# A change to a kernel

A Trainium2 kernel in raw Bass. Each change is traced through the code before it is run; then its result is given, and at the end why.

## The inputs

The reference program's inputs, by name, type and shape:

~~~text
x: float32 [100000, 64]
src: int32 [25000]
dst: int32 [25000]
edge_attr_2: float32 [25000, 2]
edge_weight: float32 [25000]
L0_gnn_W1: float32 [192, 64]
L0_gnn_b1: float32 [64]
L0_gnn_g1: float32 [64]
L0_gnn_be1: float32 [64]
L0_gnn_W2: float32 [64, 64]
L0_gnn_b2: float32 [64]
L0_gnn_g2: float32 [64]
L0_gnn_be2: float32 [64]
L0_gnn_W3: float32 [64, 64]
L0_gnn_b3: float32 [64]
L0_gnn_g3: float32 [64]
L0_gnn_be3: float32 [64]
L0_gnn_W4: float32 [64, 64]
L0_gnn_b4: float32 [64]
L0_gnn_g4: float32 [64]
L0_gnn_be4: float32 [64]
L1_gnn_Wf1: float32 [130, 64]
L1_gnn_bf1: float32 [64]
L1_gnn_Ws1: float32 [130, 64]
L1_gnn_bs1: float32 [64]
L1_gnn_gamma1: float32 [64]
L1_gnn_beta1: float32 [64]
L1_gnn_Wf2: float32 [130, 64]
L1_gnn_bf2: float32 [64]
L1_gnn_Ws2: float32 [130, 64]
L1_gnn_bs2: float32 [64]
L1_gnn_gamma2: float32 [64]
L1_gnn_beta2: float32 [64]
~~~

## The kernel

This version passes the check below. Parts that the changes do not touch are left out, as marked.

~~~python
import concourse.bass as bass
from concourse import mybir
from contextlib import ExitStack
F32 = mybir.dt.float32
BF16 = mybir.dt.bfloat16
I32 = mybir.dt.int32
ALU = mybir.AluOpType
ACT = mybir.ActivationFunctionType
AX = mybir.AxisListType
N, E, D = 100000, 25000, 64
P = 125
PN = 128
MAIN = N // PN * PN
NCOL = N // PN + 1
ECOL = E // P
GC = 8
W = GC * D
GT = 4
EG = ECOL // GT
Q = 4
BW = Q * W
BLK = 32
NB = (NCOL + BLK - 1) // BLK
LASTC = NCOL - BLK * (NB - 1)
STREAM = [(NB + 1) // 2, NB // 2]
TURNS = STREAM[0] + 1
FIRST_SPARE = N + PN
AHEAD = 25
UC = 16
UW = UC * D
NU = (NCOL + UC - 1) // UC
KA, KB = 112, P - 112
ZC = 26
ZR = 31 * ZC
NT = 128 * ZR
EPS = 1e-5
LAYERS = 4
STEPS = 2 * LAYERS
MAGIC = float(0x5F3759DF)
def wait(eng, sem, value):
    if isinstance(value, int) and value <= 0:
        return
    eng.wait_ge(sem, value)
def past(n, k):
    return not isinstance(n, int) or n >= k
def exists(j, u):
    return not isinstance(j, int) or 0 <= j < STREAM[u]
def unit(k, j):
    k, j = (k, j) if k >= 0 else (k + STEPS, j - 1)
    return (k % 2, k // 2, j) if exists(j, k % 2) else None
def landed(k, m):
    return 16 * k + 16 + (16 if isinstance(m, int) and m == NB - 1 else 0)
def final(j, u):
    return 32 if isinstance(j, int) and 2 * j + u == NB - 1 else 16
def nth(l, j, q):
    return Q * LAYERS * j + Q * l + q + 1
class Steps:
    def __init__(self, eng, sem):
        self.eng, self.sem, self.base, self.start, self.count, self.per, self.groups = eng, sem, 0, 0, 0, 0, 0
        self.last = None
    def begin(self, n):
        if self.groups == 1:
            self.per = self.count
        self.groups += 1
        written_out = isinstance(n, int) and isinstance(self.last, int)
        self.last = n
        if isinstance(n, int) and n == 0:
            self.start = self.base
        elif written_out:
            self.start = self.start + self.count
        else:
            self.start = n * self.per + self.base
        self.count = 0
    def phase(self):
        self.base = self.start + self.count
        self.start, self.count, self.groups = self.base, 0, 0
    def __call__(self, ins):
        self.count += 1
        ins.then_inc(self.sem, 1)
        self.eng.wait_ge(self.sem, self.start + self.count)
def by_pairs(eng, total, body, ahead=1, first=2):
    for g in range(first):
        body(g, g % 2)
    end = 2 * ((total - ahead) // 2)
    with eng.Fori(first // 2, end // 2) as h:
        body(2 * h, 0)
        body(2 * h + 1, 1)
    for g in range(end, total):
        body(g, g % 2)
def one_behind(eng, total, front, back):
    def body(g, parity):
        front(g, parity)
        if past(g, 1):
            back(g - 1, 1 - parity)
    by_pairs(eng, total, body, first=4)
    back(total - 1, (total - 1) % 2)
def gnn_kernel(nc, x, src, dst, attr, ew, mlp, conv, out, y_tab, x1_tab, agg_tab):
    ctx = ExitStack()
    with ctx:
        def sb(name, shape, dt=F32):
            return ctx.enter_context(nc.sbuf_tensor(name, shape, dt))
        def sem(name):
            return ctx.enter_context(nc.semaphore(name))
        def main(t):
            return t[0:MAIN, :].rearrange("(p c) d -> p (c d)", p=PN)
        ident = sb("ident", [128, 128])
        ones = sb("ones", [128, 128])
# ... lines 108 to 116 left out
        w_cen = sb("w_cen", [128, 5, D])
        w_blk = sb("w_blk", [128, LAYERS, 128])
        b_raw = sb("b_raw", [3, LAYERS, D])
        b_sum = sb("b_sum", [3, LAYERS])
        b_mean = sb("b_mean", [3, LAYERS])
        b_cen = sb("b_cen", [3, LAYERS, D])
        b_part = sb("b_part", [3, 3, LAYERS, D], BF16)
        b_rest = sb("b_rest", [3, 2, LAYERS, D])
        b_sel = sb("b_sel", [3, 3, LAYERS, D])
        b_row = sb("b_row", [3, LAYERS, GC, D], BF16)
        gain = sb("gain", [128, LAYERS])
        shift = sb("shift", [128, LAYERS])
        w_fs = sb("w_fs", [128, 2, 128])
        w_at = sb("w_at", [3 * GT, 2, GT * 128])
# ... lines 131 to 157 left out
        def carve(name, n, width):
            views[name] = [area[:, at[0] + k * width:at[0] + (k + 1) * width] for k in range(n)]
            at[0] += n * width
# ... lines 161 to 193 left out
        psum = [ctx.enter_context(nc.psum_tensor(f"bank{k}", [128, 512], F32)) for k in range(8)]
# ... lines 195 to 206 left out
        S = {name: sem(name) for name in names}
        block = ctx.enter_context(nc.Block())
        def halves(eng, dst_ap, src_ap, done):
            eng.dma_start(dst_ap[0:KA], src_ap[0:KA]).then_inc(done, 16)
            eng.dma_start(dst_ap[KA:P], src_ap[KA:P]).then_inc(done, 16)
        def block_parts(tab, tile, m):
            lanes = min(PN, tab.shape[0] - MAIN)
            if m < NB - 1:
                return [(main(tab)[:, m * BW:(m + 1) * BW], tile)]
            w = (LASTC - 1) * D
            return [(main(tab)[:, m * BW:m * BW + w], tile[:, 0:w]),
                    (tab[MAIN:MAIN + lanes, :], tile[0:lanes, w:w + D])]
        def unit_parts(tab, tile, m):
            if not isinstance(m, int) or m < NU - 1:
                return [(main(tab)[:, bass.ds(m * UW, UW)], tile)]
            w = (LASTC - 1) * D
            return [(main(tab)[:, m * UW:m * UW + w], tile[:, 0:w]), (tab[MAIN:MAIN + PN, :], tile[:, w:w + D])]
        def load_block(eng, tile, tab, m, done):
            for there, here in block_parts(tab, tile, m):
                eng.dma_start(here, there).then_inc(done, 16)
        def store_block(eng, tab, tile, m, done):
            for there, here in block_parts(tab, tile, m):
                eng.dma_start(there, here).then_inc(done, 16)
        def b8(ap):
            return ap.unsqueeze(2).to_broadcast([ap.shape[0], ap.shape[1], D])
        def cols(ap):
            return ap.rearrange("p (c d) -> p c d", d=D)
        N_ZERO = 16 * ZC
        SETUP_POOL = 5
        N_LOADS_W = 1 + LAYERS * 3
        N_LOADS_CONV = 2 * (2 * (1 + 2 * GT) + 2)
# ... lines 238 to 242 left out
        D_PE = 20
# ... lines 244 to 247 left out
        def _(sp):
# ... lines 249 to 252 left out
            def load_w(dst_ap, src_ap):
                sp.dma_start(dst_ap, src_ap).then_inc(S["loads_g"], 16)
# ... lines 255 to 260 left out
            def load_conv(dst_ap, src_ap):
                sp.dma_start(dst_ap, src_ap).then_inc(S["loads_conv"], 16)
            def load_convs(i):
                c = conv[i]
                for h, (wn, bn) in enumerate((("Wf", "bf"), ("Ws", "bs"))):
                    load_conv(w_fs[:, i, h * D:(h + 1) * D], c[wn][0:128, :])
                    for k in range(GT):
                        to = slice(k * 128 + h * D, k * 128 + (h + 1) * D)
                        load_conv(w_at[3 * k:3 * k + 2, i, to], c[wn][128:130, :])
                        load_conv(w_at[3 * k + 2:3 * k + 3, i, to], c[bn].unsqueeze(0))
                for k, name in enumerate(("gamma", "beta")):
                    load_conv(bn_gb[:, i, k, :], c[name].unsqueeze(0).to_broadcast([128, D]))
# ... lines 273 to 281 left out
            def clear(tab, k, done):
                v = tab.rearrange("(p c) d -> p (c d)", p=128)
                w = ZR // ZC * D
                sp.dma_start(v[:, k * w:(k + 1) * w], zeros).then_inc(done, 16)
            def load_z(j, u):
                if j:
                    sp.wait_ge(S[f"m_zn{u}"], nth(0, j - 1, Q - 1))
                else:
                    sp.wait_ge(S["a_scattered"], 32 * ECOL)
                load_block(sp, y_in[u], y_tab, 2 * j + u, S[f"m_y{u}"])
            def load_x(j, u):
                if j >= 2:
                    sp.wait_ge(S[f"m_stored{u}"], 16 * (j - 1))
                load_block(sp, x_in[j % 2][u], x, 2 * j + u, S[f"m_x{u}{j % 2}"])
# ... lines 296 to 320 left out
                    def load_unit(m):
                        for name, tab, tiles in (("r_x", x1_tab, r_x), ("r_a", agg_tab[0], r_a)):
                            for there, here in unit_parts(tab, tiles[m % 2], m):
                                sp.dma_start(here, there).then_inc(S[f"{name}{m % 2}"], 16)
# ... lines 325 to 334 left out
            def load_last(m):
                if m >= 4:
                    sp.wait_ge(S["f_out"], Q * (m - 3))
                for tab, tiles in ((x1_tab, l_x1), (y_tab, l_r), (agg_tab[1], l_a2)):
                    load_block(sp, tiles[m % 4], tab, m, S[f"f_in{m % 4}"])
# ... lines 340 to 347 left out
            for b in range(2):
                sp.wait_ge(S[f"f_stored{b}"], 16 * STREAM[b] + (16 if (NB - 1) % 2 == b else 0))
        @block.gpsimd
        def _(pool):
# ... lines 352 to 362 left out
            g.iota(spare_i[:, :, :].rearrange("p e (h k) -> p e h k", k=2), pattern=[[2 * P, 2], [0, GT // 2], [P, 2]], base=FIRST_SPARE, channel_multiplier=1)\
                .then_inc(S["iota_done"], 1)
            def waits(*pairs):
                for sem_, x in pairs:
                    wait(pool, sem_, x)
                pool.sem_inc(S["pool_passed"], 1)
            def gather(tab, b, e, k, done):
                g.indirect_dma_start(
                    out=rows[:, b, k, e, :], out_offset=None, in_=tab[0:N, :],
                    in_offset=bass.IndirectOffsetOnAxis(ap=g_idx[:, b, e, k:k + 1], axis=0),
                    compute_op=ALU.bypass).then_inc(done, 16)
            def scatter(tab, b, e, k, done):
                g.indirect_dma_start(
                    out=tab[:, :], out_offset=bass.IndirectOffsetOnAxis(ap=s_idx[:, b, e, k:k + 1], axis=0),
                    in_=vals[:, b, k, e, :], in_offset=None, compute_op=ALU.add).then_inc(done, 16)
            def a_gather(t, e):
                n, k = t // GT, t % GT
                if k == 0 and e == 0 and n >= 2:
                    pool.wait_ge(S[f"a_rows{n % 2}"], 128 * (n // 2))
                g.indirect_dma_start(
                    out=area[0:P, (2 * t + e) * D:(2 * t + e + 1) * D], out_offset=None, in_=x[0:N, :],
                    in_offset=bass.IndirectOffsetOnAxis(ap=end_i[:, e, t:t + 1], axis=0),
                    compute_op=ALU.bypass).then_inc(S[f"a_rows{n % 2}"], 16)
            def a_scatter(t, e):
                g.indirect_dma_start(
                    out=y_tab[:, :], out_offset=bass.IndirectOffsetOnAxis(ap=to_i[:, e, t:t + 1], axis=0),
                    in_=vals[:, t // GT % 2, t % GT, e, :], in_offset=None, compute_op=ALU.add)\
                    .then_inc(S["a_scattered"], 16)
            pool.wait_ge(S["loads_ends"], 64)
# ... lines 392 to 396 left out
            for t in range(ECOL):
                if t % GT == 0:
                    pool.wait_ge(S["a_sidx"], t // GT + 1)
                if t % 2 == 0:
                    waits((S["a_vals"], t // 2 + 1), (S["a_scattered"], 32 * t))
                for e in range(2):
                    a_scatter(t, e)
# ... lines 404 to 406 left out
                for t_, e in ahead[left:upto]:
                    a_gather(t_, e)
                left = max(left, min(upto, len(ahead)))
            assert left == len(ahead)
            step = Steps(pool, S["pool_step"])
            def inv_std(st, done):
                total, var, t, y = (st[:, k, :] for k in range(4))
                def scaled(o, i_, m, c):
                    return g.tensor_scalar(out=o, in0=i_, scalar1=m, scalar2=c, op0=ALU.mult, op1=ALU.add)
                def times(o, x_, y_):
                    return g.tensor_tensor(out=o, in0=x_, in1=y_, op=ALU.mult)
                def held(ins):
                    step(ins)
                    pool.sem_inc(S["pool_passed"], 1)
                held(scaled(var, total, 1.0 / D, EPS))
                step(scaled(y.bitcast(I32), var.bitcast(I32), -0.5, MAGIC))
                step(times(t, y, y))
                held(times(t, t, var))
                step(scaled(total, t, 0.375, -1.25))
                held(times(total, total, t))
                step(g.tensor_scalar(out=total, in0=total, scalar1=1.875, scalar2=1.0, op0=ALU.add, op1=ALU.mult))
                step(times(y, y, total))
                step(times(t, y, y))
                held(times(t, t, var))
                step(scaled(t, t, -0.5, 1.5))
                times(y, y, t).then_inc(done, 1)
            def m_turn(j, jp):
                step.begin(j)
                for k in range(STEPS):
                    if unit(k, j):
                        u, l, _ = unit(k, j)
                        waits((S[f"m_zss{u}"], nth(l, j, Q - 1)),)
                        inv_std(m_stat[:, u, :, :], S[f"m_rstd{u}"])
            by_pairs(pool, TURNS, m_turn, ahead=3)
            step.phase()
            for u in range(2):
                pool.wait_ge(S[f"m_stored{u}"], 16 * STREAM[u] + (16 if (NB - 1) % 2 == u else 0))
            for i in range(2):
                tab = x1_tab if i == 0 else agg_tab[0]
                def c_gathers(n, b, k, tab=tab):
                    for e in range(2):
                        gather(tab, b, e, k, S[f"c_rows{b}"])
                base = i * EG
                if i:
                    pool.wait_ge(S["c_xc"], base)
                    pool.wait_ge(S["c_scattered"], 16 * ECOL)
                for n in range(2):
                    pool.wait_ge(S["c_idx"], base + n + 1)
                    for k in range(GT):
                        c_gathers(n, n, k)
                pool.wait_ge(S["agg_clear"], N_ZERO * 2)
                def c_group(n, b, i=i, base=base, c_gathers=c_gathers):
                    more = not isinstance(n, int) or n + 2 < EG
                    if more:
                        waits((S["c_idx"], base + n + 3), (S["c_xc"], base + n + 1))
                    for k in range(GT):
                        if more:
                            c_gathers(n + 2, b, k)
                        if past(n, 1):
                            c_scatter(n - 1, 1 - b, k)
                def c_scatter(n, b, k, i=i, base=base):
                    if k == 0:
                        waits((S["c_sidx"], base + n + 1), (S["c_vals"], base + n + 1))
                    if k % 2 == 0:
                        waits((S["c_scattered"], 16 * (GT * (base + n) + k)),)
                    scatter(agg_tab[i], b, 0, k, S["c_scattered"])
                by_pairs(pool, EG, c_group)
                for k in range(GT):
                    c_scatter(EG - 1, (EG - 1) % 2, k)
        def newton(step, var, y, t):
            v = nc.vector
            step(v.tensor_scalar(out=y.bitcast(I32), in0=var.bitcast(I32), scalar1=-0.5, scalar2=MAGIC,
                                 op0=ALU.mult, op1=ALU.add))
            for _ in range(3):
                step(v.scalar_tensor_tensor(out=t, in0=y, scalar=-0.5, in1=y, op0=ALU.mult, op1=ALU.mult))
                step(v.tensor_tensor(out=t, in0=t, in1=var, op=ALU.mult))
                step(v.scalar_tensor_tensor(out=y, in0=t, scalar=1.5, in1=y, op0=ALU.add, op1=ALU.mult))
        def pair(rows_b):
            return rows_b.rearrange("p k e d -> p (k e) d")
        @block.vector
        def _(dve):
# ... lines 488 to 495 left out
            def p_front(m):
                dve.wait_ge(S[f"p_x{m % 3}"], landed(m // 3, m))
                step(v.tensor_reduce(out=f_stat[:, 0, :], in_=cols(pre_x[m % 3]), axis=AX.X, op=ALU.add))
                step(v.tensor_scalar(out=f_stat[:, 0, :], in0=f_stat[:, 0, :], scalar1=1.0 / D, scalar2=None,
                                     op0=ALU.mult))
                v.tensor_tensor(out=cols(pre_x[m % 3]), in0=cols(pre_x[m % 3]), in1=b8(f_stat[:, 0, :]),
                                op=ALU.subtract).then_inc(S["p_xc"], 1)
            def p_back(m):
                dve.wait_ge(S["p_sq"], m + 1)
                v.tensor_reduce(out=f_stat[:, 2, :], in_=cols(pre_sq), axis=AX.X, op=ALU.add)\
                    .then_inc(S["p_ss"], 1)
                dve.wait_ge(S["p_ss"], m + 1)
                step(v.tensor_scalar(out=f_stat[:, 3, :], in0=f_stat[:, 2, :], scalar1=1.0 / D, scalar2=EPS,
                                     op0=ALU.mult, op1=ALU.add))
                newton(step, f_stat[:, 3, :], f_stat[:, 4, :], f_stat[:, 5, :])
                for q in range(Q):
                    part = cols(pre_x[m % 3][:, q * W:(q + 1) * W])
                    v.scalar_tensor_tensor(out=part, in0=part, scalar=0.0, in1=b8(f_stat[:, 4, q * GC:(q + 1) * GC]),
                                           op0=ALU.max, op1=ALU.mult).then_inc(S["p_nrm"], 1)
            p_front(0)
            dve.wait_ge(S["loads_w"], 16 * N_LOADS_W)
            step(v.tensor_reduce(out=w_sum[:, :], in_=w_raw[:, :, :], axis=AX.X, op=ALU.add))
            step(v.tensor_scalar(out=w_mean[:, :], in0=w_sum[:, :], scalar1=1.0 / D, scalar2=None, op0=ALU.mult))
            step(v.tensor_tensor(out=w_cen[:, :, :], in0=w_raw[:, :, :], in1=b8(w_mean[:, :]), op=ALU.subtract))
            dve.wait_ge(S["w_zero"], 3)
            step(v.tensor_copy(w_blk[0:D, :, 0:D], w_cen[0:D, 1:5, :]))
            step(v.tensor_copy(w_blk[D:128, :, D:128], w_cen[D:128, 1:5, :]))
            step(v.tensor_reduce(out=b_sum[:, :], in_=b_raw[:, :, :], axis=AX.X, op=ALU.add))
            step(v.tensor_scalar(out=b_mean[:, :], in0=b_sum[:, :], scalar1=1.0 / D, scalar2=None, op0=ALU.mult))
            step(v.tensor_tensor(out=b_cen[:, :, :], in0=b_raw[:, :, :], in1=b8(b_mean[:, :]), op=ALU.subtract))
            step(v.tensor_copy(b_part[:, 0], b_cen[:, :, :]))
# ... lines 527 to 529 left out
            step(v.tensor_copy(b_part[:, 2], b_rest[:, 1]))
            step(v.tensor_scalar(out=b_sel[:, 0], in0=b_part[:, 0], scalar1=ident[0:3, 0:1], scalar2=None,
                                 op0=ALU.mult))
            for k in (1, 2):
                step(v.scalar_tensor_tensor(out=b_sel[:, k], in0=b_part[:, k], scalar=ident[0:3, k:k + 1],
                                            in1=b_sel[:, k - 1], op0=ALU.mult, op1=ALU.add))
            for l in range(LAYERS):
                step(v.tensor_copy(b_row[:, l], b_sel[:, 2, l].unsqueeze(1).to_broadcast([3, GC, D])))
            v.tensor_copy(b_sum[0:1, 0:1], b_mean[0:1, 0:1]).then_inc(S["w_ready"], 1)
# ... lines 539 to 550 left out
            def a_group(n, b):
# ... lines 552 to 555 left out
                step(v.tensor_reduce(out=st[:, 0, :], in_=ends, axis=AX.X, op=ALU.add))
                step(v.tensor_scalar(out=st[:, 1, :], in0=st[:, 0, :], scalar1=1.0 / D, scalar2=None,
                                     op0=ALU.mult))
                v.tensor_tensor(out=cols(xc[:, b]), in0=ends, in1=b8(st[:, 1, :]),
# ... lines 560 to 579 left out
                        newton(step, st[:, 3, :], st[:, 4, :], st[:, 5, :])
                        step(v.tensor_tensor(out=st[:, 6, :].rearrange("p (k e) -> p k e", e=2),
                                             in0=st[:, 4, :].rearrange("p (k e) -> p k e", e=2),
                                             in1=ew_s[:, bass.ds(GT * n, GT)].unsqueeze(2)
                                             .to_broadcast([P, GT, 2]), op=ALU.mult))
                        wait(dve, S["a_t"], 2 * (n - 1))
                        v.scalar_tensor_tensor(out=pair(hw[:, b]), in0=cols(xc[:, b]), scalar=0.0,
                                               in1=b8(st[:, 6, :]), op0=ALU.max, op1=ALU.mult)\
                            .then_inc(S["a_hw"], 1)
                tmp = r_tmp[:, b]
                step(v.tensor_tensor(out=tmp[:, 0], in0=spare[:, :, :], in1=e_key[:, b], op=ALU.subtract))
                step(v.scalar_tensor_tensor(out=tmp[:, 1], in0=repeat[:, b], scalar=1.0, in1=tmp[:, 0],
                                            op0=ALU.min, op1=ALU.mult))
                v.tensor_tensor(out=to_i[:, :, bass.ds(GT * n, GT)], in0=tmp[:, 1], in1=e_key[:, b], op=ALU.add)\
                    .then_inc(S["a_sidx"], 1)
            by_pairs(dve, EG, a_group)
            step.phase()
            def reduce_sq(u, l, j, q):
                dve.wait_ge(S[f"m_zsq{u}"], nth(l, j, q))
                v.tensor_reduce(out=m_stat[:, u, 0, q * GC:(q + 1) * GC], in_=cols(z_sq[u][:, q * W:(q + 1) * W]),
                                axis=AX.X, op=ALU.add).then_inc(S[f"m_zss{u}"], 1)
            def scale(u, l, j, q):
                dve.wait_ge(S[f"m_rstd{u}"], LAYERS * j + l + 1)
                wait(dve, S[f"m_zt{u}"], nth(l, j, q) - Q)
                z = y_in[u][:, q * W:(q + 1) * W] if l == 0 else psum[4 * u + q][:, :]
                v.tensor_tensor(out=cols(z_nrm[u][:, q * W:(q + 1) * W]), in0=cols(z),
                                in1=b8(m_stat[:, u, 3, q * GC:(q + 1) * GC]), op=ALU.mult)\
                    .then_inc(S[f"m_zn{u}"], 1)
            def m_turn(j, jp):
                for k in range(STEPS):
                    u, l = k % 2, k // 2
                    if l == 0 and exists(j - 1, u):
                        for q in range(Q):
                            c = slice(q * W, (q + 1) * W)
                            dve.wait_ge(S[f"m_back{u}"], Q * (j - 1) + q + 1)
                            if q == 0:
                                dve.wait_ge(S[f"m_x{u}{1 - jp}"], 8 * j + 8 * jp - 16 + final(j - 1, u))
                            v.tensor_tensor(out=x_in[1 - jp][u][:, c], in0=psum[4 * u + q][:, :],
                                            in1=x_in[1 - jp][u][:, c], op=ALU.add).then_inc(S[f"m_out{u}"], 1)
                    this, before = unit(k, j), unit(k - 1, j)
                    for q in range(Q):
                        if this:
                            reduce_sq(*this, q)
                        if before:
                            scale(*before, q)
            by_pairs(dve, TURNS, m_turn, ahead=3)
            step.phase()
            def offset_row(i):
                row_step.begin(i)
                offs = bn_s[0:3, i, 1, :]
                part, rest, sel = t_part[:, :, i], t_rest[:, :, i], t_sel[:, :, i]
                row_step(v.tensor_copy(part[:, 0], offs))
                row_step(v.tensor_tensor(out=rest[:, 0], in0=offs, in1=part[:, 0], op=ALU.subtract))
                row_step(v.tensor_copy(part[:, 1], rest[:, 0]))
                row_step(v.tensor_tensor(out=rest[:, 1], in0=rest[:, 0], in1=part[:, 1], op=ALU.subtract))
                row_step(v.tensor_copy(part[:, 2], rest[:, 1]))
                row_step(v.tensor_scalar(out=sel[:, 0], in0=part[:, 0], scalar1=ident[0:3, 0:1], scalar2=None,
                                         op0=ALU.mult))
                for k in (1, 2):
                    row_step(v.scalar_tensor_tensor(out=sel[:, k], in0=part[:, k], scalar=ident[0:3, k:k + 1],
                                                    in1=sel[:, k - 1], op0=ALU.mult, op1=ALU.add))
                v.tensor_copy(t_row[:, i], sel[:, 2].unsqueeze(1).to_broadcast([3, GC, D])).then_inc(S["r_row"], 1)
            def f_result(m):
                for q in range(Q):
                    c = slice(q * W, (q + 1) * W)
                    dve.wait_ge(S["f_sum"], Q * m + q + 1)
                    if m >= 2:
                        dve.wait_ge(S[f"f_stored{m % 2}"], 16 * (m // 2))
                    v.scalar_tensor_tensor(out=blk[m % 2][:, c], in0=psum[4 * (m % 2) + q][:, :], scalar=0.0,
                                           in1=l_x1[m % 4][:, c], op0=ALU.max, op1=ALU.add).then_inc(S["f_out"], 1)
            for i in range(2):
# ... lines 651 to 653 left out
                def c_front(n, b, i=i, base=base):
# ... lines 655 to 658 left out
                    if i == 0:
                        step(v.tensor_reduce(out=st[:, 0, :], in_=pair(rows[:, b]), axis=AX.X, op=ALU.add))
                        step(v.tensor_scalar(out=st[:, 1, :], in0=st[:, 0, :], scalar1=1.0 / D, scalar2=None,
                                             op0=ALU.mult))
                        v.tensor_tensor(out=cols(xc[:, b]), in0=pair(rows[:, b]), in1=b8(st[:, 1, :]),
                                        op=ALU.subtract).then_inc(S["c_xc"], 1)
                    else:
                        v.tensor_tensor(out=cols(xc[:, b]), in0=pair(rows[:, b]),
                                        in1=bn_s[0:P, 0, 0, :].unsqueeze(1).to_broadcast([P, GC, D]),
# ... lines 668 to 676 left out
                    if i == 0:
# ... lines 678 to 684 left out
                        v.scalar_tensor_tensor(out=pair(hw[:, b]), in0=cols(xc[:, b]), scalar=0.0,
                                               in1=b8(st[:, 4, :]), op0=ALU.max, op1=ALU.mult)\
                            .then_inc(S["c_hw"], 1)
                    else:
                        dve.wait_ge(S["c_xc"], c + 1)
                        step(v.tensor_tensor(out=sq[:, b], in0=xc[:, b],
# ... lines 691 to 695 left out
                def c_back(n, b, base=base):
# ... lines 697 to 699 left out
                    z = psum[4 + b][0:P, :].rearrange("p (k w) -> p k w", w=128)
                    back(v.tensor_scalar(out=dve_e[:, 0], in0=act_e[:, 0], scalar1=1.0, scalar2=None,
                                         op0=ALU.add))
                    back(v.reciprocal(out=dve_e[:, 1], in_=dve_e[:, 0]))
# ... lines 704 to 731 left out
                def c_back_and_unit(n, b, c_back=c_back):
                    c_back(n, b)
                    if not isinstance(n, int) or n < NU:
                        if isinstance(n, int) and n == 0:
                            offset_row(0)
                        r_front(n, b)
# ... lines 738 to 762 left out
                step(v.tensor_tensor(out=bn_w[:, 4:6, :], in0=sums[:, :, 0, :], in1=sums[:, :, 1, :], op=ALU.add))
                step(v.tensor_scalar(out=bn_w[:, 4:6, :], in0=bn_w[:, 4:6, :], scalar1=1.0 / N, scalar2=None,
                                     op0=ALU.mult))
                step(v.tensor_tensor(out=bn_w[:, 6, :], in0=bn_w[:, 5, :], in1=bn_w[:, 5, :], op=ALU.mult))
# ... lines 767 to 777 left out
            for m in range(NB):
                dve.wait_ge(S[f"f_in{m % 4}"], 48 * (m // 4 + 1) + (48 if m == NB - 1 else 0))
                v.tensor_tensor(out=cols(l_a2[m % 4]), in0=cols(l_a2[m % 4]),
                                in1=bn_s[:, 1, 0, :].unsqueeze(1).to_broadcast([128, BLK, D]),
# ... lines 782 to 786 left out
        def _(act):
            a = nc.scalar
            step = Steps(act, S["act_step"])
            def load(dst_ap, src_ap):
                act.dma_start(dst_ap, src_ap).then_inc(S["loads_w"], 16)
                n_loads[0] += 1
            n_loads = [0]
            for l in range(LAYERS):
                w = mlp["W1"][128:192, :] if l == 0 else mlp[f"W{l + 1}"]
                for h in range(2):
                    load(w_raw[h * D:(h + 1) * D, 1 + l, :], w)
# ... lines 798 to 800 left out
            def copy(o, i_):
                return a.activation(o, i_, ACT.Copy)
            def group_of(table, n):
                return table[:, :, bass.ds(GT * n, GT)]
            def p_squares(m):
                act.wait_ge(S["p_xc"], m + 1)
                wait(act, S["p_ss"], m)
                a.activation(pre_sq, pre_x[m % 3], ACT.Square).then_inc(S["p_sq"], 1)
            def p_evict_t(m, q):
                act.wait_ge(S["p_xt"], Q * m + q + 1)
                wait(act, S["p_z"], Q * (m - 1) + q + 1)
                copy(pre_ht[:, q * W:(q + 1) * W], psum[q][:, :]).then_inc(S["p_ht"], 1)
            def p_evict_z(m, q):
                act.wait_ge(S["p_z"], Q * m + q + 1)
                wait(act, S["p_stored"], 16 * m)
                copy(pre_z[:, q * W:(q + 1) * W], psum[4 + q][:, :]).then_inc(S["p_ze"], 1)
# ... lines 817 to 826 left out
            act.wait_ge(S["p_ss"], NB)
            copy(e_key[:, 0], group_of(end_f, 0)).then_inc(S["key_ready"], 1)
            def a_group(n, b):
                act.wait_ge(S["a_xc"], n + 1)
                a.activation(sq[:, b], xc[:, b], ACT.Square).then_inc(S["a_sq"], 1)
                def keep_sums(h):
                    w = 2 * n + h
                    act.wait_ge(S["a_t"], w + 1)
                    wait(act, S["a_v"], w - 1)
                    copy(s_t[:, h, :], psum[2 + h][:, 0:4 * P]).then_inc(S["a_ts"], 1)
                def keep_values(h):
                    w = 2 * n + h
                    act.wait_ge(S["a_v"], w + 1)
                    wait(act, S["a_scattered"], 64 * (w - 3))
                    copy(vals[:, b, 2 * h:2 * h + 2].rearrange("p k e d -> p e k d"),
                         psum[4 + h][0:P, 0:4 * D].rearrange("p (e k d) -> p e k d", e=2, k=2))\
                        .then_inc(S["a_vals"], 1)
                keep_sums(0)
                if not isinstance(n, int) or n + 1 < EG:
                    wait(act, S["a_sidx"], n)
                    copy(e_key[:, 1 - b], group_of(end_f, n + 1)).then_inc(S["key_ready"], 1)
                keep_sums(1)
                keep_values(0)
                keep_values(1)
            by_pairs(act, EG, a_group, ahead=3)
            act.wait_ge(S["loads_g"], 16 * 4 * LAYERS)
            def m_turn(j, jp):
                for k in range(STEPS):
                    this, before = unit(k, j), unit(k - 1, j)
                    if this:
                        u, l, _ = this
                        for q in range(Q):
                            if l:
                                act.wait_ge(S[f"m_z{u}"], (LAYERS - 1) * Q * j + Q * (l - 1) + q + 1)
                                z = psum[4 * u + q][:, :]
                            else:
                                act.wait_ge(S[f"m_y{u}"], 16 * j + final(j, u))
                                z = y_in[u][:, q * W:(q + 1) * W]
                            wait(act, S[f"m_zss{u}"], nth(l, j, q) - Q)
                            a.activation(z_sq[u][:, q * W:(q + 1) * W], z, ACT.Square)\
                                .then_inc(S[f"m_zsq{u}"], 1)
                    if before:
                        u, l, jb = before
                        for q in range(Q):
                            act.wait_ge(S[f"m_zt{u}"], nth(l, jb, q))
                            a.activation(h_t[u][:, q * W:(q + 1) * W], psum[4 * u + q][:, :], ACT.Tanh,
                                         bias=shift[:, l:l + 1], scale=gain[:, l:l + 1]).then_inc(S[f"m_h{u}"], 1)
            by_pairs(act, TURNS, m_turn, ahead=3)
            for i in range(2):
                base = i * EG
                if i:
                    act.wait_ge(S["c_rows1"], EG * 64)
                    act.wait_ge(S["c_rows0"], EG * 64)
                for n in range(2):
                    copy(g_idx[:, n], group_of(end_i, n)).then_inc(S["c_idx"], 1)
                def c_slots(n, b, base=base):
                    c = n + base
                    wait(act, S["c_same"], c - 1)
                    copy(e_key[:, b], group_of(end_f, n)).then_inc(S["c_slots"], 1)
                    wait(act, S["c_att"], c - 1)
                    copy(e_at[:, b, :, 0:2], at_s[:, bass.ds(GT * n, GT), :]).then_inc(S["c_slots"], 1)
                c_slots(0, 0)
                act.wait_ge(S["c_rows0"], i * EG * 64 + 128)
                copy(g_idx[:, 0], group_of(end_i, 2)).then_inc(S["c_idx"], 1)
                def c_body(n, b, i=i, base=base, c_slots=c_slots):
                    c = n + base
                    if i == 0:
                        act.wait_ge(S["c_xc"], c + 1)
                        a.activation(sq[:, b], xc[:, b], ACT.Square).then_inc(S["c_sq"], 1)
                    act.wait_ge(S["c_att"], c + 1)
                    copy(at_t[:, b, :], psum[6][0:3 * GT, 384:384 + P]).then_inc(S["c_atc"], 1)
                    if not isinstance(n, int) or n + 1 < EG:
                        c_slots(n + 1, 1 - b)
                    if past(n, 1):
# ... lines 901 to 903 left out
                    a.activation(zt[:, 0:Q * P], psum[2][:, 0:Q * P], ACT.Relu).then_inc(S["c_zt"], 1)
                    if i and past(n, 1) and (not isinstance(n, int) or n - 1 < NU):
                        r_squares(n - 1, 1 - b)
                    if i == 0:
                        act.wait_ge(S["c_hw"], c + 1)
                        copy(h_keep[0:P, bass.ds(n * W, W)], hw[:, b].rearrange("p k e d -> p (k e d)"))\
                            .then_inc(S["c_keep"], 1)
                    if not isinstance(n, int) or n + 3 < EG:
                        act.wait_ge(S[f"c_rows{1 - b}"], i * EG * 64 + (n + b) * 64 + 128)
                        copy(g_idx[:, 1 - b], group_of(end_i, n + 3)).then_inc(S["c_idx"], 1)
                    if past(n, 1):
                        c_results(n - 1, 1 - b)
                    if i and past(n, 2):
                        r_results(n - 2, b)
                def r_squares(m, b):
                    act.wait_ge(S["r_xc"], m + 1)
                    wait(act, S["r_ss"], m)
                    a.activation(r_sq, r_x[b], ACT.Square).then_inc(S["r_sq"], 1)
                def r_results(m, b):
                    for q in range(2):
                        act.wait_ge(S["r_sum"], 2 * m + q + 1)
                        wait(act, S["r_stored"], 16 * m)
                        a.activation(r_o[:, q * W:(q + 1) * W], psum[1 + 2 * q][:, :], ACT.Relu)\
                            .then_inc(S["r_out"], 1)
                def c_messages(n, b, base=base):
                    c = n + base
                    step.begin(n)
                    act.wait_ge(S["c_z"], c + 1)
                    wait(act, S["c_msg"], c)
                    z = psum[4 + b][0:P, :].rearrange("p (k w) -> p k w", w=128)
                    step(a.activation(act_e[:, 1], z[:, :, D:], ACT.Abs))
                    step(a.activation(act_e[:, 2], act_e[:, 1], ACT.Exp, scale=-1.0))
                    a.activation(act_e[:, 3], act_e[:, 2], ACT.Ln, bias=ones[0:P, 0:1])
                    a.activation(act_e[:, 0], z[:, :, 0:D], ACT.Exp, scale=-1.0).then_inc(S["c_act"], 1)
                def c_results(n, b, base=base):
                    c = n + base
                    wait(act, S["c_scattered"], 16 * GT * (c - 1))
                    copy(s_idx[:, b, 0], to_i[:, 0, bass.ds(GT * n, GT)]).then_inc(S["c_sidx"], 1)
                    act.wait_ge(S["c_v"], GT * (c + 1))
                    copy(vals[:, b, :, 0, :], psum[6][0:P, 0:GT * D].rearrange("p (k d) -> p k d", d=D))\
                        .then_inc(S["c_vals"], 1)
                by_pairs(act, EG, c_body, ahead=3, first=4)
                c_messages(EG - 1, (EG - 1) % 2)
                c_results(EG - 1, (EG - 1) % 2)
# ... lines 948 to 957 left out
        def _(pe):
# ... lines 959 to 962 left out
            def key_row(b, e, k, bank, at_c):
                return t_.matmul(bank[0:P, at_c:at_c + P], e_key[:, b, e, k:k + 1].to_broadcast([P, P]), idp,
                                 start=True, stop=True)
            def a_keys(n, b, h):
                wait(pe, S["a_same"], 2 * n + h - 1)
                for c in range(4):
                    last = key_row(b, c // 2, 2 * h + c % 2, psum[h], c * P)
                last.then_inc(S["a_r"], 1)
            def four(bank, source, q):
                for a in range(Q):
                    last = t_.transpose(bank[:, a * 128:(a + 1) * 128],
                                        source[:, q * W + a * 128:q * W + (a + 1) * 128], ident[:, :])
                return last
            def layer(bank, source, l, q):
                t_.matmul(bank[:, :], ones3[:, :], b_row[:, l].rearrange("p c d -> p (c d)"), start=True, stop=False)
                for a in range(Q):
                    last = t_.matmul(bank[:, a * 128:(a + 1) * 128],
                                     source[:, q * W + a * 128:q * W + (a + 1) * 128], w_blk[:, l, :],
                                     start=False, stop=(a == Q - 1))
                return last
            for m in range(NB):
                for q in range(Q + 1):
# ... lines 985 to 995 left out
            def a_group(n, b):
                a_keys(n, b, 1)
                pe.wait_ge(S["a_hw"], n + 1)
                def target_sums(h):
                    w = 2 * n + h
                    pe.wait_ge(S["a_same"], w + 1)
                    wait(pe, S["a_ts"], w - 1)
                    for e in range(2):
                        for k in range(2):
                            last = t_.matmul(psum[2 + h][e * D:(e + 1) * D, 0:4 * P], hw[:, b, 2 * h + k, 1 - e, :],
                                             a_same[h][:, 2 * e + k, :], start=k == 0, stop=k == 1)
                    last.then_inc(S["a_t"], 1)
                def times_w1(h):
                    w = 2 * n + h
                    pe.wait_ge(S["a_ts"], w + 1)
                    wait(pe, S["a_vals"], w - 1)
                    for c in range(4):
                        last = t_.matmul(psum[4 + h][0:P, c * D:(c + 1) * D], s_t[:, h, c * P:(c + 1) * P],
                                         w_cen[:, 0, :], start=True, stop=True)
                    last.then_inc(S["a_v"], 1)
                target_sums(0)
                target_sums(1)
                times_w1(0)
                if not isinstance(n, int) or n + 1 < EG:
                    pe.wait_ge(S["key_ready"], n + 2)
                    a_keys(n + 1, 1 - b, 0)
                times_w1(1)
            by_pairs(pe, EG, a_group)
            pe.wait_ge(S["a_scattered"], 32 * ECOL)
            def m_turn(j, jp):
                for k in range(STEPS):
                    u, l = k % 2, k // 2
                    bank = psum[4 * u:4 * u + 4]
                    if l == 0 and exists(j - 1, u):
                        for q in range(Q):
                            pe.wait_ge(S[f"m_h{u}"], nth(LAYERS - 1, j - 1, q))
                            four(bank[q], h_t[u], q).then_inc(S[f"m_back{u}"], 1)
                    if l and exists(j, u):
                        for q in range(Q):
                            pe.wait_ge(S[f"m_h{u}"], nth(l - 1, j, q))
                            layer(bank[q], h_t[u], l, q).then_inc(S[f"m_z{u}"], 1)
                    before = unit(k - 1, j)
                    if before:
                        ub, lb, jb = before
                        for q in range(Q):
                            pe.wait_ge(S[f"m_zn{ub}"], nth(lb, jb, q))
                            if lb == 0 and past(jb, 1):
                                pe.wait_ge(S[f"m_out{ub}"], Q * (jb - 1) + q + 1)
                            four(psum[4 * ub + q], z_nrm[ub], q).then_inc(S[f"m_zt{ub}"], 1)
            by_pairs(pe, TURNS, m_turn, ahead=3)
            for i in range(2):
                base = i * EG
                if i == 0:
                    pe.wait_ge(S["loads_conv"], 16 * N_LOADS_CONV)
                    for u in range(2):
                        pe.wait_ge(S[f"m_out{u}"], STREAM[u] * Q)
                else:
                    pe.wait_ge(S["bn_done"], 1)
                def c_keys(n, b, base=base):
                    wait(pe, S["c_same"], n + base)
                    for k in range(GT):
                        last = key_row(b, 0, k, psum[0], k * P)
                    last.then_inc(S["c_r"], 1)
                pe.wait_ge(S["c_slots"], 2 * base + 2)
                c_keys(0, 0)
                def r_sums(m, b, q):
                    bank, part = psum[1 + 2 * q], slice(q * W, (q + 1) * W)
                    if q == 0:
                        pe.wait_ge(S["r_row"], 1)
                        pe.wait_ge(S["r_p"], m + 1)
                        pe.wait_ge(S["r_h"], m + 1)
                    wait(pe, S["r_out"], 2 * (m - 1) + q + 1 if past(m, 1) else 0)
                    t_.matmul(bank[:, :], ones3[:, :], t_row[:, 0].rearrange("p c d -> p (c d)"),
                              start=True, stop=False)
                    t_.matmul(bank[:, :], ident[:, :], r_a[b][:, part], start=False, stop=False)
                    t_.matmul(bank[:, :], ident[:, :], r_x[b][:, part], start=False, stop=True)\
                        .then_inc(S["r_sum"], 1)
                def c_front(n, b, i=i, base=base, c_keys=c_keys):
# ... lines 1074 to 1080 left out
                    for k in range(GT):
                        last = t_.transpose(psum[2][:, k * P:(k + 1) * P],
                                            hw[:, b, k].rearrange("p e d -> p (e d)"), idp)
                    last.then_inc(S["c_ht"], 1)
                    if i and past(n, 2):
                        r_sums(n - 2, b, 0)
                    pe.wait_ge(S["c_atc"], c + 1)
# ... lines 1088 to 1090 left out
                    for k in range(GT):
                        last = t_.matmul(psum[4 + b][0:P, k * 128:(k + 1) * 128], zt[:, k * P:(k + 1) * P],
                                         w_fs[:, i, :], start=False, stop=(k == GT - 1))
                    last.then_inc(S["c_z"], 1)
                    if i and past(n, 2):
                        r_sums(n - 2, b, 1)
                    if not isinstance(n, int) or n + 1 < EG:
                        pe.wait_ge(S["c_slots"], 2 * c + 4)
                        c_keys(n + 1, 1 - b)
                def c_back(n, b, base=base):
# ... lines 1101 to 1103 left out
                    for h in range(2):
                        t_.matmul(psum[7][:, 0:1], flat[:, h * 128:(h + 1) * 128], ones[0:P, 0:1],
                                  start=not past(n, 1) and h == 0,
                                  stop=isinstance(n, int) and n == EG - 1 and h == 1)
                    wait(pe, S["c_vals"], c)
                    pe.wait_ge(S["c_same"], c + 1)
                    for k in range(GT):
                        for j in range(2):
                            last = t_.matmul(psum[6][0:P, k * D:(k + 1) * D],
                                             same[:, b, k // 2 * 2 + j, k % 2 * P:(k % 2 + 1) * P],
                                             msg[:, b, k // 2 * 2 + j, :], start=j == 0, stop=j == 1)
                        last.then_inc(S["c_v"], 1)
                one_behind(pe, EG, c_front, c_back)
                pe.wait_ge(S["c_same"], EG * (i + 1))
# ... lines 1118 to 1122 left out
                for m in range(NB):
                    pe.wait_ge(S[f"d_in{m % 4}"], d_loads[i][m])
                    pairs = (D_PE if m < NB - 1 else LASTC) // 2
                    for j in range(pairs):
                        pair_ = d_slot[m % 4][:, j * 128:(j + 1) * 128]
                        last = t_.matmul(psum[0][:, 0:128], pair_, pair_, start=m == 0 and j == 0,
                                         stop=m == NB - 1 and j == pairs - 1)
                    last.then_inc(S["d_used"], 1)
                pe.wait_ge(S["bn_ready"], 2 * (i + 1))
                pe.wait_ge(S["d_red"], i + 1)
                t_.matmul(psum[1][:, 0:128], ones[:, :], bn_x[:, 0], start=True, stop=False)
                t_.matmul(psum[1][:, 0:D], ones[:, :], bn_w[:, 9, :], start=False, stop=True)
                last = t_.matmul(psum[1][:, 128:256], ones[:, :], bn_x[:, 1], start=True, stop=True)
                last.then_inc(S["bn_sum"], 1)
            pe.wait_ge(S["r_row"], 2)
            for m in range(NB):
                pe.wait_ge(S[f"f_in{m % 4}"], 48 * (m // 4 + 1) + (48 if m == NB - 1 else 0))
                for q in range(Q):
                    bank, part = psum[4 * (m % 2) + q], slice(q * W, (q + 1) * W)
# ... lines 1142 to 1148 left out
_MLP = [f"{n}{l}" for l in range(1, 5) for n in ("W", "b", "g", "be")]
_CONV = ["Wf", "bf", "Ws", "bs", "gamma", "beta"]
def kernel(**inputs):
# ... lines 1152 to 1156 left out
    for name, value in inputs.items():
        a = np.ascontiguousarray(value)
        arrays[f"in_{name}"] = a
        aps[name] = nc.dram_tensor(f"in_{name}", a.shape, mybir.dt.from_np(a.dtype), kind="ExternalInput").ap()
    out = nc.dram_tensor("out", (N, D), F32, kind="ExternalOutput").ap()
    tables = [nc.dram_tensor(name, (NT, D), F32).ap() for name in ("y_tab", "x1_tab", "agg1_tab", "agg2_tab")]
# ... lines 1163 to 1169 left out
~~~

## The check

Each version is built for the chip and then run in the instruction-level simulator with its race detector on. The run must end, and the outputs must be finite and agree with the reference within bounds. A version can fail by a data race, a semaphore race, a deadlock, NaN or inf, wrong values, a read of memory that it has not written, or a refusal by the build. The simulator fills memory that was never written with NaN and refuses most reads of bytes that still belong to an earlier tile.

## Change 1, to the kernel above

~~~diff
--- before.py
+++ after.py
@@ -45,9 +45,15 @@
     return not isinstance(n, int) or n >= k
 def exists(j, u):
     return not isinstance(j, int) or 0 <= j < STREAM[u]
+def due(k, j):
+    k, j = (k, j) if k >= 0 else (k + STEPS, j - 1)
+    l = k // 2
+    if k % 2 == 0:
+        return 0, l, j
+    return 1, (l + 2) % LAYERS, j - 1 if l < 2 else j
 def unit(k, j):
-    k, j = (k, j) if k >= 0 else (k + STEPS, j - 1)
-    return (k % 2, k // 2, j) if exists(j, k % 2) else None
+    u, l, jb = due(k, j)
+    return (u, l, jb) if exists(jb, u) else None
 def landed(k, m):
     return 16 * k + 16 + (16 if isinstance(m, int) and m == NB - 1 else 0)
 def final(j, u):
@@ -56,24 +62,23 @@
     return Q * LAYERS * j + Q * l + q + 1
 class Steps:
     def __init__(self, eng, sem):
-        self.eng, self.sem, self.base, self.start, self.count, self.per, self.groups = eng, sem, 0, 0, 0, 0, 0
-        self.last = None
+        self.eng, self.sem, self.base, self.start, self.count = eng, sem, 0, 0, 0
+        self.last, self.loop = None, None
     def begin(self, n):
-        if self.groups == 1:
-            self.per = self.count
-        self.groups += 1
-        written_out = isinstance(n, int) and isinstance(self.last, int)
-        self.last = n
         if isinstance(n, int) and n == 0:
-            self.start = self.base
-        elif written_out:
+            self.start, self.loop = self.base, None
+        elif isinstance(n, int) and isinstance(self.last, int):
             self.start = self.start + self.count
         else:
-            self.start = n * self.per + self.base
+            if self.loop is None:
+                self.loop = self.last + 1, self.start + self.count, self.count
+            first, start, per = self.loop
+            self.start = (n - first) * per + start
+        self.last = n
         self.count = 0
     def phase(self):
         self.base = self.start + self.count
-        self.start, self.count, self.groups = self.base, 0, 0
+        self.start, self.count = self.base, 0
     def __call__(self, ins):
         self.count += 1
         ins.then_inc(self.sem, 1)
@@ -434,8 +439,8 @@
                 step.begin(j)
                 for k in range(STEPS):
                     if unit(k, j):
-                        u, l, _ = unit(k, j)
-                        waits((S[f"m_zss{u}"], nth(l, j, Q - 1)),)
+                        u, l, jb = unit(k, j)
+                        waits((S[f"m_zss{u}"], nth(l, jb, Q - 1)),)
                         inv_std(m_stat[:, u, :, :], S[f"m_rstd{u}"])
             by_pairs(pool, TURNS, m_turn, ahead=3)
             step.phase()
@@ -607,7 +612,7 @@
                     .then_inc(S[f"m_zn{u}"], 1)
             def m_turn(j, jp):
                 for k in range(STEPS):
-                    u, l = k % 2, k // 2
+                    u, l, _ = due(k, j)
                     if l == 0 and exists(j - 1, u):
                         for q in range(Q):
                             c = slice(q * W, (q + 1) * W)
@@ -854,15 +859,15 @@
                 for k in range(STEPS):
                     this, before = unit(k, j), unit(k - 1, j)
                     if this:
-                        u, l, _ = this
+                        u, l, jb = this
                         for q in range(Q):
                             if l:
-                                act.wait_ge(S[f"m_z{u}"], (LAYERS - 1) * Q * j + Q * (l - 1) + q + 1)
+                                act.wait_ge(S[f"m_z{u}"], (LAYERS - 1) * Q * jb + Q * (l - 1) + q + 1)
                                 z = psum[4 * u + q][:, :]
                             else:
-                                act.wait_ge(S[f"m_y{u}"], 16 * j + final(j, u))
+                                act.wait_ge(S[f"m_y{u}"], 16 * jb + final(jb, u))
                                 z = y_in[u][:, q * W:(q + 1) * W]
-                            wait(act, S[f"m_zss{u}"], nth(l, j, q) - Q)
+                            wait(act, S[f"m_zss{u}"], nth(l, jb, q) - Q)
                             a.activation(z_sq[u][:, q * W:(q + 1) * W], z, ACT.Square)\
                                 .then_inc(S[f"m_zsq{u}"], 1)
                     if before:
@@ -1024,15 +1029,15 @@
             pe.wait_ge(S["a_scattered"], 32 * ECOL)
             def m_turn(j, jp):
                 for k in range(STEPS):
-                    u, l = k % 2, k // 2
+                    u, l, jb = due(k, j)
                     bank = psum[4 * u:4 * u + 4]
                     if l == 0 and exists(j - 1, u):
                         for q in range(Q):
                             pe.wait_ge(S[f"m_h{u}"], nth(LAYERS - 1, j - 1, q))
                             four(bank[q], h_t[u], q).then_inc(S[f"m_back{u}"], 1)
-                    if l and exists(j, u):
+                    if l and exists(jb, u):
                         for q in range(Q):
-                            pe.wait_ge(S[f"m_h{u}"], nth(l - 1, j, q))
+                            pe.wait_ge(S[f"m_h{u}"], nth(l - 1, jb, q))
                             layer(bank[q], h_t[u], l, q).then_inc(S[f"m_z{u}"], 1)
                     before = unit(k - 1, j)
                     if before:
~~~

### Trace

1. The hunks in order.
 - `due(k, j)` is new and `unit` goes through it: stream, layer and block for slot k.
 - `Steps` loses `per` and `groups` and gains `loop`. This touches every step semaphore.
 - Pool `m_turn`: the wait on `m_zss{u}` uses jb.
 - Vector `m_turn`: u and l come from `due`. This touches `m_back`, `m_out`, `x_in` and banks 4u+q.
 - Scalar `m_turn`: `m_z`, `m_y` and `m_zss` targets use jb.
 - Tensor `m_turn`: the layer and back transposes are placed by `due`.

2. Constants: NCOL = 782, NB = 25, STREAM = [13, 12], TURNS = 14. `by_pairs(..., TURNS, ..., ahead=3)` writes out turns 0 and 1, gives end = 2*(11//2) = 10, loops over turns 2..9, and writes out 10..13.

3. `due` by hand. Even k: stream 0, layers 0..3 of block j. k = 1, 3: stream 1, layers 2, 3 of block j-1. k = 5, 7: stream 1, layers 0, 1 of block j. k = -1 becomes slot 7 of turn j-1, so stream 1, layer 1, block j-1, which is the unit just ahead of slot 0. Turn 0 has four units of stream 0 and two of stream 1 (block -1 fails `exists`). Turns 1..11 have eight. Turn 12 has stream 0 block 12 (four) and stream 1 block 11 layers 2, 3 (two). Turn 13 has none. The total is 6+88+6 = 100 = 25*4. In the loop jb runs from 1 to 9, so the symbolic `exists` answer of True is right.

4. Does `Steps` still give the right start when turn 0 is shorter? `inv_std` calls `step` or `held` 11 times; its last instruction increments `done`. Turn 0 counts 66. begin(1): both integers, start 66, count then 88. begin(2h): last = 1, loop = (2, 154, 88), start (2h-2)*88+154. At 2h+1 the same record gives 88 more. begin(10): last is symbolic, start 8*88+154 = 858, which is 66+9*88 = 858. begin(11) gives 946, begin(12) 1034 with 66 more, and begin(13) 1100 with none. This total matches 100*11. The old rule would have taken 66 as the period, so this rewrite is needed and agrees.

5. Do the other users of `Steps` survive? `c_messages` is begun with n-1 in a first=4 body: 0, 1, 2 written out, then 2h-1 from h = 2, which is 3. The record's first is last+1 = 3. In the second convolution begin(0) clears `loop`. `offset_row` begins with 0 and then 1, both integers. `phase()` leaves `loop` set, but the next begin in the shown users is with 0. a_group, c_front, c_back and r_front are partly left out; their begin lines are not visible. For uniform groups old and new formulas are equal.

6. Counter targets for stream 1. Block jb, layer l: `m_zss`, `m_zsq`, `m_zn`, `m_zt`, `m_h` use nth(l, jb, q) = 16*jb+4*l+q+1. The stream's sequence is 0:0, 0:1, 0:2, 0:3, 1:0, still consecutive. At turn 1, k = 1, the layer is 2 of block 0: the tensor engine waits `m_h1` for nth(1, 0, q) = 5+q. The scalar engine waits `m_z1` at 12*0+4*1+q+1 = 5+q, and layers 1 and 2 add four each, so layer 2 reaches 5..8. In turn 1, k = 5, `m_y1` is awaited at 16*1+16 = 32, the second load. The last block's extra load has j = 12, u = 0, reached only as an integer.

7. Can the in-order queues block each other? At k = 0 of turn j the scalar engine does squares of (0,0,j), then tanh of (1,1,j-1); that tanh waits `m_zt1`. The tensor engine issues those transposes at k = 0 after the back transposes of stream 0, whose `m_h0` came from the tanh at k = 7 of turn j-1. The transposes wait `m_zn1`, from `scale` at vector k = 0. That waits `m_rstd1`, whose Pool unit was slot 7 of turn j-1, behind `m_zss1` from vector slot 7. At k = 1 layer 2 then has its `m_h1`. Each edge goes to an earlier slot or an earlier position; no cycle.

8. The moved tail of stream 1 is at k = 5. Turn j, k = 4: vector `scale(1, 3, j-1)`, tensor `four` to `m_zt1`, scalar tanh to `m_h1` nth(3, j-1, q). At k = 5 the tensor engine waits exactly that, writes banks 4+q by `four`, and increments `m_back1`. The vector engine waits Q*(j-1)+q+1 and adds. At k = 6 the tensor engine overwrites the banks with the transposes of (1,0,j), after `m_out1` at Q*(j-1)+q+1. With jb = j for layer 0, `past(jb, 1)` skips only block 0. Block 11: tanh at turn 12, k = 4; back and add at turn 12, k = 5, where exists(11, 1) holds. Turn 13 does stream 0 block 12 only. `m_out1` ends at 48 = STREAM[1]*Q.

9. Can `m_stat[:, 1]` be overwritten too early? `reduce_sq(1, 0, j, q)` at k = 5 writes row 0, which Pool uses as scratch for (1,3,j-1). The vector engine passed `m_rstd1` for that unit in `scale` at k = 4, so Pool had finished. Pool rewrites row 3 for (1,0,j) only after `m_zss1` of all four parts; those reductions come after the adds, which waited on `m_back1`, hence on `m_zn1` of that `scale`. Row 3's reads are complete.

10. `z_sq[1]`, `z_nrm[1]`, `h_t[1]`: squares wait nth-Q on `m_zss1`; `scale` waits nth-Q on `m_zt1`. Tanh of (1,0,j) overwrites `h_t[1]` after `m_zt1` at k = 6, after the back transposes at k = 5; the Trainium skill's TensorE page says matmuls start and complete in program order. Bank reads by squares and by `scale` are separated by `m_zss`, then `m_rstd`. Streams use disjoint banks 0-3 and 4-7, so the new pairing raises no bank conflict.

11. Loads and stores. `load_z(j, 1)` waits `m_zn1` nth(0, j-1, 3), now at k = 6 of turn j-1; `load_x(j, 1)` waits for the store of block j-2, added at k = 5 of turn j-1. Both precede turn j, where slot 0 is the first use of any block-j load. The sync loop that orders loads and stores is left out; with each needed event in turn j-1 for loads of block j, neither placement of the stream 1 waits starves stream 0. `x_in[1-jp][1]` is added at turn j under its load wait; its parity stays that of j-1, and the refill waits `m_stored1` 16*j.

12. `pool_passed` gets the same total, 100 units; no consumer of it is visible. The end of the phase is gated by final `m_out` and `m_stored` totals, unchanged.

13. Weighing. The riskiest new access is the back transpose and add of stream 1 at k = 5, on banks 4-7. It is closed by the `m_h`, `m_back` and `m_out` waits indexed with j-1. The shorter first turn is closed by `self.loop`. The remaining doubt is the unseen sync order and unseen begins. The forecast is a pass.

Verdict before the run: it passes the check (chance of passing: 88 in 100).

### Result

The version passed the check. It also gave the right result on a Trainium2 chip.

## Why change 1 passed

A near version deadlocked:

~~~text
DeadlockException: Deadlock detected!
simulate(): machine quiescent with 46 timeline(s) still parked — deadlock:
  core 0 I-11701: parked on SemWait { wait: SyncWait { sync_type: semaphore, id: 157, ant_name: Some("m_zt1"), wait_mode: sem_ge_imm, wait_value: Some(9), wait_reg: None }, receive_overhead_ns: 8 }
  core 0 I-15563: parked on SemWait { wait: SyncWait { sync_type: semaphore, id: 155, ant_name: Some("m_zn1"), wait_mode: sem_ge_imm, wait_value: Some(9), wait_reg: None }, receive_overhead_ns: 29 }
[cut]
~~~

From that version to this one:

~~~diff
--- before.py
+++ after.py
@@ -440,6 +440,6 @@
                 for k in range(STEPS):
                     if unit(k, j):
-                        u, l, _ = unit(k, j)
-                        waits((S[f"m_zss{u}"], nth(l, j, Q - 1)),)
+                        u, l, jb = unit(k, j)
+                        waits((S[f"m_zss{u}"], nth(l, jb, Q - 1)),)
                         inv_std(m_stat[:, u, :, :], S[f"m_rstd{u}"])
             by_pairs(pool, TURNS, m_turn, ahead=3)
~~~

The tightest place is the shorter first turn combined with `return 1, (l + 2) % LAYERS, j - 1 if l < 2 else j`. In slots 1 and 3 stream 1 finishes layers 2 and 3 of the previous block, so each cumulative target must use that block. For Pool this is `waits((S[f"m_zss{u}"], nth(l, jb, Q - 1)),)`.

At turn 1, slot 1, the unit is layer 2 of block 0. The passing target is nth(2, 0, 3) = 12, which the four `reduce_sq` increments of that unit supply. The near version used `j`, so its target was nth(2, 1, 3) = 28. That needs layer 2 of block 1, a turn later.

Pool therefore parks with `m_rstd1` at 2. `scale(1, 2, 0, q)` waits for `LAYERS * j + l + 1` = 3, so `m_zn1` stays at 8. The message shows exactly the next values: a wait on `m_zn1` for 9 and one on `m_zt1` for 9, both nth(2, 0, 0). These fit the tensor engine's transpose wait and the scalar engine's tanh wait. The cut message does not print Pool's own wait; its value follows from the code.

The deciding rule comes from the code: a target on a cumulative semaphore must not exceed what the work ahead of it can supply.

The trace in hindsight. The forecast was right. Steps 6 and 7 decided it: step 6 gives `m_zss` its target with jb, and step 7 follows the chain from `m_zss1` through `m_rstd1` and `m_zn1` to `m_zt1`. Neither works out Pool's target of 12 at turn 1, slot 1, and step 13 ranks another access as riskiest, though the chain of step 7 covers this one. 

The recount agrees: 100 units, 11 steps each, Pool starts 66, 154, 858, 946, 1034 and 1100, and `m_out1` ending at 48. Steps 5 and 11 rested partly on left-out lines: other `begin` calls and the sync order. The pass settles those doubts for the simulator, and the chip run gave the right result.

To carry over. When one stream of an interleaved pipeline is shifted so that some slots serve the previous block, recompute every engine's cumulative wait target in the first shifted slot with the unit's own block index, and check that work already reachable can supply it.
